# A change to a kernel

A Trainium2 kernel in raw Bass. Each change is traced through the code before it is run; then its result is given, and at the end why.

## The inputs

From the reference program:

~~~python
kernel_name = 'mk_cond_resid_d1_seqx_r4_bcbf13'
_drawn_inputs = setup_inputs
def setup_inputs(seed: int=0):
    np.random.seed(seed)
    _w = jnp.asarray
    def _rec_inputs():
        import jax
        import jax.numpy as jnp
        _rk = jax.random.key(seed)
        x = 7.22e-05 + 1 * jax.random.normal(jax.random.fold_in(_rk, 1), (16, 256, 256), jnp.float32)
        _lenS = 256 - jax.random.randint(jax.random.fold_in(_rk, 7), (16,), 0, max(1, 256 // 4) + 1, jnp.int32)
        _lenS2 = 256 - jax.random.randint(jax.random.fold_in(_rk, 8), (16,), 0, max(1, 256 // 4) + 1, jnp.int32)
        cond_512 = 0.0061147 + 1.02565 * jax.random.normal(jax.random.fold_in(_rk, 11), (16, 128), jnp.float32)
        return (x, cond_512)
    x, cond_512 = _rec_inputs()
    def _L0_cond_setup():
        import jax, jax.numpy as jnp
        import numpy as np
        import math
        HEAD_NUM = 16
        EPS = 1e-08
        def modulated_linear(x, s, aff_w, aff_b, w, b):
            style = s @ aff_w.T + aff_b
            w_mod = w[None, :, :] * style[:, None, :]
            demod = jax.lax.rsqrt(jnp.sum(w_mod * w_mod, axis=2) + EPS)
            w_mod = w_mod * demod[:, :, None]
            return jnp.einsum('bni,boi->bno', x, w_mod) + b
        key = jax.random.key(seed)
        ks = jax.random.split(key, 6)
        B, N, F, S = (8, 256, 256, 128)
        return {'x': jax.random.normal(ks[0], (B, N, F), dtype=jnp.float32), 's': jax.random.normal(ks[1], (B, S), dtype=jnp.float32), 'k_aff_w': jax.random.normal(ks[2], (F, S), dtype=jnp.float32) * 0.02, 'k_aff_b': jnp.ones((F,), dtype=jnp.float32), 'k_w': jax.random.normal(ks[3], (F, F), dtype=jnp.float32) * 0.02, 'k_b': jnp.zeros((F,), dtype=jnp.float32), 'o_aff_w': jax.random.normal(ks[4], (F, S), dtype=jnp.float32) * 0.02, 'o_aff_b': jnp.ones((F,), dtype=jnp.float32), 'o_w': jax.random.normal(ks[5], (F, F), dtype=jnp.float32) * 0.02, 'o_b': jnp.zeros((F,), dtype=jnp.float32)}
    _L0_cond_all = _L0_cond_setup()
    _L0_cond_in = {k: v for k, v in _L0_cond_all.items() if k in ('k_aff_w', 'k_aff_b', 'k_w', 'k_b', 'o_aff_w', 'o_aff_b', 'o_w', 'o_b')}
    del _L0_cond_all
    return {'x': x, 'cond_512': cond_512, 'L0_cond_k_aff_w': _L0_cond_in['k_aff_w'], 'L0_cond_k_aff_b': _L0_cond_in['k_aff_b'], 'L0_cond_k_w': _L0_cond_in['k_w'], 'L0_cond_k_b': _L0_cond_in['k_b'], 'L0_cond_o_aff_w': _L0_cond_in['o_aff_w'], 'L0_cond_o_aff_b': _L0_cond_in['o_aff_b'], 'L0_cond_o_w': _L0_cond_in['o_w'], 'L0_cond_o_b': _L0_cond_in['o_b']}
def setup_inputs(seed=0):
    import zlib
    import numpy as np
    out = dict(_drawn_inputs(seed))
    spreads = {'L0_cond_k_aff_b': (1.0, 0.2),
     'L0_cond_k_b': (0.0, 0.1),
     'L0_cond_o_aff_b': (1.0, 0.2),
     'L0_cond_o_b': (0.0, 0.1)}
    factors = {}
    for name, (base, spread) in spreads.items():
        noise = np.random.default_rng([zlib.crc32(name.encode()), seed]).standard_normal(out[name].shape)
        drawn = base * np.exp(spread * noise) if base else spread * noise
        out[name] = jnp.asarray(drawn.astype(out[name].dtype))
    for name, factor in factors.items():
        out[name] = (out[name] * factor).astype(out[name].dtype)
    return out
~~~

## The kernel

This version passes the check below. Parts that the changes do not touch are left out, as marked.

~~~python
from contextlib import ExitStack
import concourse.bass as bass
from concourse import mybir
BATCH, SEQ, FEAT, COND, HEADS = 16, 256, 256, 128, 16
DIM = FEAT // HEADS
P = 128
UNIT = 512
UNITS = BATCH * SEQ // UNIT
HALF_UNIT = UNIT // 2
BPU = UNIT // SEQ
CH = FEAT // P
PACK = P // DIM
OCTETS = UNIT // PACK
TILES = OCTETS // PACK
HT = TILES // 2
GROUPS = 4
# ... lines 17 to 39 stand in the diff
            return ctx.enter_context(nc.sbuf_tensor(name, shape, fp32))
        def pb(name, shape):
            return ctx.enter_context(nc.psum_tensor(name, shape, fp32))
        def sem(name):
            return ctx.enter_context(nc.semaphore(name))
        head = FEAT + BATCH + 2 * 2 * CH + PACK
        par = sb("par", [P, params.shape[1]])
        affine = [par[:, 0:FEAT], par[:, head:head + FEAT]]
        cond = par[:, FEAT:FEAT + BATCH]
        at = FEAT + BATCH
        affine_bias = par[:, at:at + 4].rearrange("p (m c) -> p m c", m=2)
        out_bias = par[:, at + 4:at + 8].rearrange("p (m c) -> p m c", m=2)
        block_mask = par[:, at + 8:head]
        ident = par[:, head + FEAT:head + FEAT + P]
        wT = sb("wT", [P, 2, CH, FEAT])
        w_sq = sb("w_sq", [P, 2, CH, FEAT])
        style = sb("style", [P, 2, CH, BATCH])
        style_sq = sb("style_sq", [P, 2, CH, BATCH])
        var = sb("var", [P, 2, CH, BATCH])
        root = sb("root", [P, 2, CH, BATCH])
        inv0 = sb("inv0", [P, 2, CH, BATCH])
        newton = sb("newton", [P, 2, CH, BATCH])
        newton2 = sb("newton2", [P, 2, CH, BATCH])
# ... lines 63 to 69 stand in the diff
        blocks1 = sb("blocks1", [P, PACK, OCTETS, HEADS])
        blocks2 = sb("blocks2", [P, PACK, OCTETS, DE])
        row_max = sb("row_max", [P, 2, HT, PACK])
        attn = sb("attn", [P, 2, HT, PACK, HEADS])
        k_sjc = sb("k_sjc", [P, OCTETS, DIM])
        a_stat = sb("a_stat", [P, PAD + OCTETS * STRIP])
        inv_sum = sb("inv_sum", [P, GROUPS, 2, PACK])
        mixed = sb("mixed", [P, DIM, PACK, TILES])
# ... lines 78 to 87 stand in the diff
            "p (m c b) -> p m c b", m=2, c=CH)
        k_cols = k_stat[:, PAD:].rearrange("p (n w) -> p n w", w=STRIP)[:, :, 0:HEADS]
# ... lines 90 to 97 stand in the diff
        pads_zeroed, blocks_zeroed, ones_set = sem("pads_zeroed"), sem("blocks_zeroed"), sem("ones_set")
        xs_ready = sem("xs_ready")
        k_projected = [sem(f"k_projected{c}") for c in range(CH)]
        k_evacuated = [sem(f"k_evacuated{c}") for c in range(CH)]
        k_stored = [sem(f"k_stored{c}") for c in range(CH)]
        k_sd_loaded, k_sj_loaded = sem("k_sd_loaded"), sem("k_sj_loaded")
        k_stat_ready, blocks1_ready = sem("k_stat_ready"), sem("blocks1_ready")
        blocks1_act = sem("blocks1_act")
        k_sj_copied = sem("k_sj_copied")
        blocks2_act, blocks2_pool = sem("blocks2_act"), sem("blocks2_pool")
        scored, max_ready, centered, exp_ready = sem("scored"), sem("max_ready"), sem("centered"), sem("exp_ready")
        attn_turned, a_stat_ready = sem("attn_turned"), sem("a_stat_ready")
        mix_done, inv_ready, mix_divided = sem("mix_done"), sem("inv_ready"), sem("mix_divided")
        o_stored, oT_loaded, os_ready = sem("o_stored"), sem("oT_loaded"), sem("os_ready")
        y_projected = [sem(f"y_projected{c}") for c in range(CH)]
# ... lines 113 to 118 stand in the diff
            sp.dma_start(par[:, 0:head], params[:, 0:head]).then_inc(params_loaded, 16)
            def load_w(m):
                sp.dma_start(wT[:, m], weights[m].rearrange("(c p) o -> p c o", p=P)).then_inc(weights_loaded[m], 16)
            def counts(u):
# ... lines 123 to 136 stand in the diff
                    sp.wait_ge(k_stored[c], dmas)
                wait_positive(sp, k_stat_ready, halves)
                for s in range(PACK):
                    sp.dma_start(k_sd[DIM * s:DIM * (s + 1)],
                                 k_scratch[u, s].rearrange("(h d) n -> d h n", d=DIM)).then_inc(k_sd_loaded, 16)
            def load_sj(u):
                u, _, halves, _, dmas = counts(u)
                for c in range(CH):
                    sp.wait_ge(k_stored[c], dmas)
                wait_positive(sp, k_sj_copied, u)
                sp.dma_start(k_sj[:].rearrange("p d n -> p (d n)"),
                             k_scratch[u].rearrange("s (j d) n -> (s j) (d n)", d=DIM)).then_inc(k_sj_loaded, 16)
            def turn_o(u):
                u, _, _, groups, dmas = counts(u)
                sp.wait_ge(mix_divided, groups)
                sp.dma_start(o_scratch[u].rearrange("v (h d) n -> (v h) (d n)", d=DIM),
                             mixed[:].rearrange("p d s t -> p (d s t)")).then_inc(o_stored, 16)
                sp.wait_ge(o_stored, dmas)
                wait_positive(sp, os_ready, u)
                for c in range(CH):
                    sp.dma_start(oT[:, c, :].rearrange("p (v n) -> p v n", v=PACK),
                                 o_scratch[u, :, c * P:(c + 1) * P, :].rearrange("v p n -> p v n")
                                 ).then_inc(oT_loaded, 16)
            def store_y(u):
                u, next_u, _, _, _ = counts(u)
                for c in range(CH):
                    sp.wait_ge(y_added[c], next_u)
                    sp.dma_start(y[u, c], yT[:, c, :]).then_inc(y_stored[c], 16)
            load_w(0)
            load_x(0)
            sp.dma_start(par[:, head:], params[:, head:]).then_inc(ident_loaded, 16)
# ... lines 168 to 201 stand in the diff
                for c in range(CH):
                    last = pe.matmul(style_sum[:, m, c, :], affine[m][:, c * P:(c + 1) * P], cond, start=True, stop=True)
                last.then_inc(style_summed, 1)
            def sum_var(m):
                pe.wait_ge(style_squared, m + 1)
                pe.wait_ge(w_squared, m + 1)
                for c in range(CH):
                    for i in range(CH):
                        last = pe.matmul(var_sum[:, m, c, :], w_sq[:, m, i, c * P:(c + 1) * P], style_sq[:, m, i, :],
                                         start=(i == 0), stop=(i == CH - 1))
                last.then_inc(var_summed, 1)
            def project(u, c):
                pe.wait_ge(xs_ready, u + 1)
                for i in range(CH):
                    last = pe.matmul(proj[c][:], wT[:, 0, i, c * P:(c + 1) * P], xs[:, i, :],
                                     start=(i == 0), stop=(i == CH - 1))
                last.then_inc(k_projected[c], 1)
            def finish(u, c):
                pe.wait_ge(os_ready, u + 1)
                for i in range(CH):
                    last = pe.matmul(proj[c][:], wT[:, 1, i, c * P:(c + 1) * P], os_[:, i, :],
                                     start=(i == 0), stop=(i == CH - 1))
                last.then_inc(y_projected[c], 1)
# ... lines 225 to 232 stand in the diff
                        for strip in range(4):
                            n = (h * HT + t) * PACK + 2 * strip + half
                            col = PAD + n * STRIP - half * PAD
                            last = pe.matmul(score[h][STRIP * strip:STRIP * (strip + 1), t], k_stat[:, col:col + STRIP],
                                             blocks1[:, :, n, :], start=(half == 0), stop=(half == 1))
                last.then_inc(scored, 1)
            def turn(u, h):
                pe.wait_ge(exp_ready, 2 * u + h + 1)
                wait_positive(pe, a_stat_ready, 2 * u + h - 1)
                for t in range(HT):
                    last = pe.transpose(turned[h][:, t].rearrange("p s h -> p (s h)"),
                                        attn[:, h, t].rearrange("p s j -> p (s j)"), ident)
                last.then_inc(attn_turned, 1)
            def mix_values(u, h):
# ... lines 247 to 249 left out
                for k in range(2):
                    g = 2 * h + k
                    wait_positive(pe, mix_divided, GROUPS * u + g - 1)
                    for t in range(2):
                        for half in range(2):
                            for strip in range(4):
                                n = (2 * g + t) * PACK + 2 * strip + half
                                col = PAD + n * STRIP - half * PAD
                                last = pe.matmul(mix[g % 2][STRIP * strip:STRIP * (strip + 1), t], a_stat[:, col:col + STRIP],
                                                 blocks2[:, :, n, :], start=(half == 0), stop=(half == 1))
                    last.then_inc(mix_done, 1)
# ... lines 261 to 264 left out
            for u in range(AHEAD):
                for c in range(CH):
                    wait_positive(pe, k_evacuated[c], u)
                    project(u, c)
                    if (u, c) == (0, 0):
                        pe.wait_ge(ident_loaded, 16)
# ... lines 271 to 278 stand in the diff
                    if ahead:
# ... lines 280 to 302 stand in the diff
            def styles(m):
                dve.wait_ge(style_summed, m + 1)
                for c in range(CH):
                    dve.tensor_scalar(style[:, m, c, :], style_sum[:, m, c, :], affine_bias[:, m, c:c + 1], None,
                                      ALU.add).then_inc(style_ready, 1)
                dve.wait_ge(style_ready, CH * (m + 1))
                dve.tensor_tensor(style_sq[:, m], style[:, m], style[:, m], ALU.mult).then_inc(style_squared, 1)
            def square_w(m):
                dve.wait_ge(weights_loaded[m], 16)
                dve.tensor_tensor(w_sq[:, m], wT[:, m], wT[:, m], ALU.mult).then_inc(w_squared, 1)
            def demodulation(m):
                dve.wait_ge(var_summed, m + 1)
                dve.tensor_scalar(var[:, m], var_sum[:, m], EPS, None, ALU.add).then_inc(var_ready, 1)
# ... lines 316 to 318 left out
                dve.tensor_tensor(newton[:, m], inv0[:, m], inv0[:, m], ALU.mult).then_inc(demod_step, 1)
                dve.wait_ge(demod_step, 4 * m + 2)
                dve.tensor_tensor(newton2[:, m], newton[:, m], var[:, m], ALU.mult).then_inc(demod_step, 1)
                dve.wait_ge(demod_step, 4 * m + 3)
                dve.tensor_scalar(newton[:, m], newton2[:, m], -0.5, 1.5, ALU.mult, ALU.add).then_inc(demod_step, 1)
                dve.wait_ge(demod_step, 4 * m + 4)
                dve.tensor_tensor(demod[:, m], newton[:, m], inv0[:, m], ALU.mult).then_inc(demod_ready, 1)
# ... lines 326 to 337 stand in the diff
                wait_positive(dve, scored, 2 * u + h - 1)
                n0 = h * OCTETS // 2
                dve.tensor_copy(k_cols[:, n0:n0 + OCTETS // 2, :],
                                 k_sd[:, :, n0:n0 + OCTETS // 2].rearrange("p h n -> p n h")).then_inc(k_stat_ready, 1)
            def spread1(u, h, terms=PACK):
                dve.wait_ge(k_stat_ready, 2 * u + h + 1)
                wait_positive(dve, scored, 2 * u + h - 1)
                n0 = h * OCTETS // 2
                for s in range(terms):
                    last = dve.tensor_scalar(blocks1[:, s, n0:n0 + OCTETS // 2, :], k_cols[:, n0:n0 + OCTETS // 2, :],
                                             block_mask[:, s:s + 1], None, ALU.mult)
                last.then_inc(blocks1_ready, 1)
            def center(u, h):
                dve.wait_ge(scored, 2 * u + h + 1)
                dve.tensor_reduce(row_max[:, h], score[h][:], AX.X, ALU.max).then_inc(max_ready, 1)
                dve.wait_ge(max_ready, 2 * u + h + 1)
                wait_positive(dve, attn_turned, 2 * u + h - 1)
                dve.tensor_tensor(attn[:, h].rearrange("p t s j -> p (t s) j"), score[h][:].rearrange("p t s j -> p (t s) j"),
                                  row_max[:, h].rearrange("p t s -> p (t s)").unsqueeze(2).to_broadcast([P, HT * PACK, HEADS]),
                                  ALU.subtract).then_inc(centered, 1)
            def divide(u, g):
                dve.wait_ge(mix_done, GROUPS * u + g + 1)
                dve.reciprocal(inv_sum[:, g], mix[g % 2][:, :, :, DIM]).then_inc(inv_ready, 1)
# ... lines 361 to 367 stand in the diff
            def scale_o(u):
                dve.wait_ge(oT_loaded, CH * 16 * (u + 1))
                for c in range(CH):
                    wait_positive(dve, y_projected[c], u)
                for i in range(CH):
                    for b in range(BPU):
                        dst = os_[:, i, :].rearrange("p (v r) -> p v r", v=PACK)[:, :, b * OCTETS // 2:(b + 1) * OCTETS // 2]
                        src = oT[:, i, :].rearrange("p (v r) -> p v r", v=PACK)[:, :, b * OCTETS // 2:(b + 1) * OCTETS // 2]
                        last = dve.tensor_scalar(dst, src, style[:, 1, i, bass.ds(BPU * u + b, 1)], None, ALU.mult)
                last.then_inc(os_ready, 1)
            styles(0)
            square_w(0)
            scale_x(0)
            demodulation(0)
            styles(1)
# ... lines 383 to 395 stand in the diff
                    spread_stat(u + 1, 0)
# ... lines 397 to 404 stand in the diff
                    spread_stat(u + 1, 1)
# ... lines 406 to 418 stand in the diff
            pool.memset(blocks2[:], 0.0).then_inc(blocks_zeroed, 1)
            pool.memset(a_stat[:], 0.0).then_inc(pads_zeroed, 1)
            pool.wait_ge(params_loaded, 16)
            pool.wait_ge(blocks_zeroed, 2)
            pool.wait_ge(pads_zeroed, 2)
            for s in range(PACK):
                pool.tensor_copy(blocks2[:, s, :, DIM], block_mask[:, s:s + 1].to_broadcast([P, OCTETS])
                                 ).then_inc(ones_set, 1)
            def spread2(u, h):
                pool.wait_ge(k_sj_copied, u + 1)
                wait_positive(pool, mix_done, GROUPS * u + 2 * h - 2)
                n0 = h * OCTETS // 2
                for s in range(ACT_TERMS, PACK):
                    last = pool.tensor_tensor(blocks2[:, s, n0:n0 + OCTETS // 2, 0:DIM],
                                              k_sjc[:, n0:n0 + OCTETS // 2, :],
                                              block_mask[:, s:s + 1].unsqueeze(2).to_broadcast([P, OCTETS // 2, DIM]),
                                              ALU.mult)
                last.then_inc(blocks2_pool, 1)
            def add_x(u):
                for c in range(CH):
                    pool.wait_ge(y_evacuated[c], u + 1)
                    y_view = yT[:, c, :].rearrange("p (v r) -> p v r", v=PACK)
                    pool.tensor_tensor(y_view, y_view, xT[:, u, c, :].rearrange("p (r v) -> p v r", v=PACK),
# ... lines 442 to 459 stand in the diff
                act.wait_ge(var_ready, m + 1)
                act.activation(root[:, m], var[:, m], ACT.Sqrt).then_inc(root_ready, 1)
# ... lines 462 to 472 stand in the diff
                act.activation(attn[:, h], attn[:, h], ACT.Exp, scale=SCALE).then_inc(exp_ready, 1)
            def copy_turned(u, h):
                act.wait_ge(attn_turned, 2 * u + h + 1)
                wait_positive(act, mix_done, GROUPS * u + 2 * h - 2)
                n0 = h * OCTETS // 2
                act.activation(a_cols[:, n0:n0 + OCTETS // 2, :], turned[h][:].rearrange("p t v h -> p (t v) h"),
                               ACT.Copy).then_inc(a_stat_ready, 1)
            def copy_sj(u):
                act.wait_ge(k_sj_loaded, 16 * (u + 1))
                wait_positive(act, blocks2_act, 2 * u)
                wait_positive(act, blocks2_pool, 2 * u)
# ... lines 484 to 491 stand in the diff
                n0 = h * OCTETS // 2
                for s in range(ACT_TERMS):
                    last = act.activation(blocks2[:, s, n0:n0 + OCTETS // 2, 0:DIM],
                                          k_sjc[:, n0:n0 + OCTETS // 2, :],
                                          ACT.Copy, scale=block_mask[:, s:s + 1])
                last.then_inc(blocks2_act, 1)
            def evacuate_y(u, c):
                act.wait_ge(y_projected[c], u + 1)
                wait_positive(act, y_stored[c], 16 * u)
                for b in range(BPU):
                    q = BPU * u + b
                    half = slice(b * OCTETS // 2, (b + 1) * OCTETS // 2)
                    last = act.activation(yT[:, c, :].rearrange("p (v r) -> p v r", v=PACK)[:, :, half],
# ... lines 505 to 512 stand in the diff
                                          ACT.Copy, scale=block_mask[:, s:s + 1])
                last.then_inc(blocks1_act, 1)
            roots(0)
            for c in range(CH):
# ... lines 517 to 563 stand in the diff
    import concourse.bacc as bacc
    from concourse.bass_utils import run_bass_kernel_spmd
    fp32 = mybir.dt.float32
    x_in = np.ascontiguousarray(np.asarray(x).reshape(UNITS, UNIT, CH, P).transpose(0, 2, 3, 1))
    def column(v):
        return np.asarray(v).reshape(CH, P).T
    mask = np.repeat(np.eye(PACK, dtype=np.float32), DIM, axis=0)
    params = np.ascontiguousarray(np.concatenate([
        np.asarray(L0_cond_k_aff_w).T, np.asarray(cond_512).T,
        column(L0_cond_k_aff_b), column(L0_cond_o_aff_b), column(L0_cond_k_b), column(L0_cond_o_b),
        mask, np.asarray(L0_cond_o_aff_w).T, np.eye(P, dtype=np.float32)], axis=1))
    weights = np.ascontiguousarray(np.stack([np.asarray(L0_cond_k_w).T, np.asarray(L0_cond_o_w).T]))
# ... lines 576 to 583 stand in the diff
~~~

## The check

Each version is built for the chip and then run in the instruction-level simulator with its race detector on. The run must end, and the outputs must be finite and agree with the reference within bounds. A version can fail by a data race, a semaphore race, a deadlock, NaN or inf, wrong values, a read of memory that it has not written, or a refusal by the build. The simulator fills memory that was never written with NaN and refuses most reads of bytes that still belong to an earlier tile. The race detector takes semaphore waits and drains, with what follows from them, as order. Queue order serves between TensorE's matmuls and transposes, except in the row-tile case below; on another engine it does not order a compute instruction's write after an earlier compute instruction's read, whatever the distance. It also counts as data races, when nothing orders them, two engines on one PSUM bank and 32-partition quadrant, reads included; two matmuls from different row tiles of one tiling mode into one bank and quadrant; and two Pool instructions in which different Q7 cores both read or both write the same 16 partitions, the cores being counted from each operand's start partition. A wait on an engine's compute instruction covers its earlier compute instructions. Most reads of SBUF or PSUM bytes last written under another tensor's name are refused, padding included.

## Change 1, to the kernel above

~~~diff
--- before.py
+++ after.py
@@ -17,23 +17,25 @@
 STRIP = 32
 PAD = DIM
 DE = DIM + 1
-EARLY = 5
-AHEAD = 3
-PEEL = 2
+EARLY_X = 6
+AHEAD = 4
+LAST = UNITS - 1
 EPS = 1e-8
 SCALE = 1.0 / float(DIM) ** 0.5
 FIRST_TERMS = 5
+SHARED = ((0, 0), (0, 1), (1, 1))
 ACT_TERMS = 4
 def wait_positive(engine, semaphore, value):
     if not isinstance(value, int) or value > 0:
         engine.wait_ge(semaphore, value)
-def build(nc, x, params, weights, y):
+def build(nc, x, params, weights, y, y_last):
     fp32 = mybir.dt.float32
     ALU = mybir.AluOpType
     ACT = mybir.ActivationFunctionType
     AX = mybir.AxisListType
     k_scratch = nc.dram_tensor("k_scratch", (UNITS, PACK, FEAT, OCTETS), fp32, kind="Internal").ap()
     o_scratch = nc.dram_tensor("o_scratch", (UNITS, PACK, FEAT, OCTETS), fp32, kind="Internal").ap()
+    o_last = nc.dram_tensor("o_last", (2, PACK, FEAT, OCTETS // 2), fp32, kind="Internal").ap()
     ctx = ExitStack()
     with ctx:
         def sb(name, shape):
@@ -63,7 +65,7 @@
         demod = sb("demod", [P, 2, CH, BATCH])
         xT = sb("xT", [P, UNITS, CH, UNIT])
         xs = sb("xs", [P, CH, UNIT])
-        kT = sb("kT", [P, CH, UNIT])
+        kT = sb("kT", [P, AHEAD, CH, UNIT])
         k_sd = sb("k_sd", [P, HEADS, OCTETS])
         k_sj = sb("k_sj", [P, DIM, OCTETS])
         k_stat = sb("k_stat", [P, PAD + OCTETS * STRIP])
@@ -78,10 +80,16 @@
         oT = sb("oT", [P, CH, UNIT])
         os_ = sb("os", [P, CH, UNIT])
         yT = sb("yT", [P, CH, UNIT])
+        x_last = sb("x_last", [P, CH, UNIT])
         proj = [pb(f"proj{c}", [P, UNIT]) for c in range(CH)]
         score = [pb(f"score{h}", [P, HT, PACK, HEADS]) for h in range(2)]
         turned = [pb(f"turned{h}", [P, HT, PACK, HEADS]) for h in range(2)]
         mix = [pb(f"mix{g}", [P, 2, PACK, DE]) for g in range(2)]
+        mixed_halves = mixed[:].rearrange("p d s t -> p (d s t)").rearrange("p (a d s t) -> p a d s t", a=2, d=DIM, s=PACK)
+        y_banks = [[proj[c][:, 0:HALF_UNIT] for c in range(CH)],
+                   [score[c][:].rearrange("p t s j -> p (t s j)")[:, 0:HALF_UNIT] for c in range(CH)]]
+        def half_view(buffer, h, c):
+            return buffer[:, c, h * HALF_UNIT:(h + 1) * HALF_UNIT].rearrange("p (v n) -> p v n", v=PACK)
         style_sum = turned[0][:, 0].rearrange("p s h -> p (s h)")[:, 0:2 * CH * BATCH].rearrange(
             "p (m c b) -> p m c b", m=2, c=CH)
         var_sum = turned[1][:, 0].rearrange("p s h -> p (s h)")[:, 0:2 * CH * BATCH].rearrange(
@@ -90,8 +98,7 @@
         a_cols = a_stat[:, PAD:].rearrange("p (n w) -> p n w", w=STRIP)[:, :, 0:HEADS]
         params_loaded, ident_loaded = sem("params_loaded"), sem("ident_loaded")
         weights_loaded = [sem(f"weights_loaded{m}") for m in range(2)]
-        x_loaded = [sem(f"x_loaded{u}") for u in range(EARLY)]
-        x_rest_loaded = sem("x_rest_loaded")
+        x_loaded = [sem(f"x_loaded{u}") for u in range(UNITS)]
         style_summed, style_ready, style_squared = sem("style_summed"), sem("style_ready"), sem("style_squared")
         w_squared, var_summed, var_ready = sem("w_squared"), sem("var_summed"), sem("var_ready")
         root_ready, demod_step, demod_ready = sem("root_ready"), sem("demod_step"), sem("demod_ready")
@@ -113,6 +120,10 @@
         y_evacuated = [sem(f"y_evacuated{c}") for c in range(CH)]
         y_added = [sem(f"y_added{c}") for c in range(CH)]
         y_stored = [sem(f"y_stored{c}") for c in range(CH)]
+        halves_stored = [sem(f"half{h}_stored") for h in range(2)]
+        halves_loaded = [sem(f"half{h}_loaded") for h in range(2)]
+        x_biased, halves_scaled, halves_finished = sem("x_biased"), sem("halves_scaled"), sem("halves_finished")
+        halves_added, y_last_stored = sem("halves_added"), sem("y_last_stored")
         block = ctx.enter_context(nc.Block())
         @block.sync
         def _(sp):
@@ -123,14 +134,7 @@
                 values = (u, u + 1, 2 * u, GROUPS * (u + 1), 16 * (u + 1))
                 return values if isinstance(u, int) else tuple(sp.snap(sp.to_reg(v)) for v in values)
             def load_x(u):
-                early = isinstance(u, int) and u < EARLY
-                if not early:
-                    wait_positive(sp, x_rest_loaded, 16 * (u - EARLY) if isinstance(u, int) else
-                                  sp.snap(sp.to_reg(16 * (u - EARLY))))
-                source = x[u] if isinstance(u, int) else x[bass.ds(u, 1)].rearrange("u c p t -> (u c) p t")
-                target = xT[:, u] if isinstance(u, int) else xT[:, bass.ds(u, 1)].rearrange("p u c t -> p (u c) t")
-                sp.dma_start(target, source.rearrange("c p t -> p c t")
-                             ).then_inc(x_loaded[u] if early else x_rest_loaded, 16)
+                sp.dma_start(xT[:, u], x[u].rearrange("c p t -> p c t")).then_inc(x_loaded[u], 16)
             def load_sd(u):
                 u, _, halves, _, dmas = counts(u)
                 for c in range(CH):
@@ -168,34 +172,51 @@
             load_x(1)
             load_w(1)
             load_x(2)
+            load_x(3)
             load_sd(0)
             load_sj(0)
-            load_x(3)
+            load_x(4)
             load_sd(1)
             load_sj(1)
-            load_x(4)
+            load_x(5)
             load_sd(2)
-            def unit(u, load=True, sd=True, sj=True):
-                if load:
-                    load_x(u + AHEAD + 1)
+            def unit(u, sd=True):
                 turn_o(u - 1)
-                if sj:
-                    load_sj(u + 1)
+                load_sj(u + 1)
                 if not isinstance(u, int) or u > 1:
                     store_y(u - 2)
                 if sd:
                     load_sd(u + 2)
-            for u in range(1, PEEL):
+            for u in range(1, UNITS - EARLY_X + 1):
+                load_x(u + EARLY_X - 1)
                 unit(u)
-            with sp.Fori(PEEL, UNITS - AHEAD - 1) as u:
+            with sp.Fori(UNITS - EARLY_X + 1, LAST - 1) as u:
                 unit(u)
-            for u in range(UNITS - AHEAD - 1, UNITS):
-                unit(u, load=False, sd=u + 2 < UNITS, sj=u + 1 < UNITS)
-            turn_o(UNITS - 1)
-            store_y(UNITS - 2)
-            store_y(UNITS - 1)
-            for c in range(CH):
-                sp.wait_ge(y_stored[c], 16 * UNITS)
+            unit(LAST - 1, sd=False)
+            def store_half(h):
+                sp.wait_ge(mix_divided, GROUPS * LAST + 2 * (h + 1))
+                sp.dma_start(o_last[h].rearrange("v (h d) n -> (v h) (d n)", d=DIM),
+                             mixed_halves[:, h].rearrange("p d s t -> p (d s t)")).then_inc(halves_stored[h], 16)
+            def load_half(h):
+                sp.wait_ge(halves_stored[h], 16)
+                for c in range(CH):
+                    sp.dma_start(half_view(oT, h, c), o_last[h, :, c * P:(c + 1) * P, :].rearrange("v p n -> p v n")
+                                 ).then_inc(halves_loaded[h], 16)
+            turn_o(LAST - 1)
+            store_half(0)
+            sp.wait_ge(os_ready, LAST)
+            load_half(0)
+            store_y(LAST - 2)
+            store_half(1)
+            load_half(1)
+            store_y(LAST - 1)
+            for h in range(2):
+                for c in range(CH):
+                    sp.wait_ge(halves_added, CH * h + c + 1)
+                    sp.dma_start(y_last[h, c], yT[:, c, h * HALF_UNIT:(h + 1) * HALF_UNIT]).then_inc(y_last_stored, 16)
+            for c in range(CH):
+                sp.wait_ge(y_stored[c], 16 * LAST)
+            sp.wait_ge(y_last_stored, 16 * 2 * CH)
         @block.tensor
         def _(pe):
             def sum_style(m):
@@ -225,8 +246,8 @@
             def scores(u, h):
                 pe.wait_ge(k_stat_ready, 2 * u + h + 1)
                 pe.wait_ge(blocks1_ready, 2 * u + h + 1)
-                if isinstance(u, int) and u == 0:
-                    pe.wait_ge(blocks1_act, h + 1)
+                if isinstance(u, int) and (u, h) in SHARED:
+                    pe.wait_ge(blocks1_act, SHARED.index((u, h)) + 1)
                 wait_positive(pe, centered, 2 * u + h - 1)
                 for t in range(HT):
                     for half in range(2):
@@ -271,8 +292,7 @@
                         sum_style(1)
                 if u == 0:
                     sum_var(1)
-            def unit(u, ahead=True):
-                behind = not isinstance(u, int) or u > 0
+            def unit(u, ahead=False):
                 scores(u, 0)
                 scores(u, 1)
                 for c in range(CH):
@@ -280,23 +300,35 @@
                         pe.wait_ge(k_evacuated[c], u + AHEAD)
                         wait_positive(pe, y_evacuated[c], u - 1)
                         project(u + AHEAD, c)
+                    else:
+                        pe.wait_ge(k_evacuated[c], UNITS)
+                        pe.wait_ge(y_evacuated[c], u - 2)
+                        finish(u - 2, c)
                     turn(u, c)
                 mix_values(u, 0)
                 mix_values(u, 1)
-                if behind:
+                if ahead and 0 < u < AHEAD - 1:
                     for c in range(CH):
-                        pe.wait_ge(k_evacuated[c], u + AHEAD + 1 if ahead else UNITS)
+                        pe.wait_ge(k_evacuated[c], u + AHEAD + 1)
                         wait_positive(pe, y_evacuated[c], u - 1)
                         finish(u - 1, c)
-            for u in range(PEEL):
+            for u in range(AHEAD):
+                unit(u, ahead=True)
+            with pe.Fori(AHEAD, UNITS) as u:
                 unit(u)
-            with pe.Fori(PEEL, UNITS - AHEAD) as u:
-                unit(u)
-            for u in range(UNITS - AHEAD, UNITS):
-                unit(u, ahead=False)
-            for c in range(CH):
-                pe.wait_ge(y_evacuated[c], UNITS - 1)
-                finish(UNITS - 1, c)
+            for c in range(CH):
+                pe.wait_ge(y_evacuated[c], LAST - 1)
+                finish(LAST - 1, c)
+            for h in range(2):
+                pe.wait_ge(halves_scaled, h + 1)
+                for c in range(CH):
+                    if h == 0:
+                        pe.wait_ge(y_evacuated[c], LAST)
+                    for i in range(CH):
+                        last = pe.matmul(y_banks[h][c], wT[:, 1, i, c * P:(c + 1) * P],
+                                         os_[:, i, h * HALF_UNIT:(h + 1) * HALF_UNIT],
+                                         start=(i == 0), stop=(i == CH - 1))
+                    last.then_inc(halves_finished, 1)
         @block.vector
         def _(dve):
             dve.memset(k_stat[:], 0.0).then_inc(pads_zeroed, 1)
@@ -326,12 +358,11 @@
             def scale_x(u):
                 for c in range(CH):
                     wait_positive(dve, k_projected[c], u)
-                early = isinstance(u, int) and u < EARLY
-                dve.wait_ge(x_loaded[u] if early else x_rest_loaded, 16 if early else 16 * (u - EARLY + 1))
+                dve.wait_ge(x_loaded[u], 16)
                 for i in range(CH):
                     for b in range(BPU):
                         last = dve.tensor_scalar(xs[:, i, b * SEQ:(b + 1) * SEQ], xT[:, u, i, b * SEQ:(b + 1) * SEQ],
-                                                 style[:, 0, i, bass.ds(BPU * u + b, 1)], None, ALU.mult)
+                                                 style[:, 0, i, BPU * u + b:BPU * u + b + 1], None, ALU.mult)
                 last.then_inc(xs_ready, 1)
             def spread_stat(u, h):
                 dve.wait_ge(k_sd_loaded, PACK * 16 * (u + 1))
@@ -361,7 +392,9 @@
                 dve.wait_ge(inv_ready, GROUPS * u + g + 1)
                 if g == 0:
                     wait_positive(dve, o_stored, 16 * u)
-                dve.tensor_tensor(mixed[:, :, :, 2 * g:2 * g + 2].rearrange("p d s t -> p t s d"),
+                tiles = (mixed_halves[:, g // 2, :, :, 2 * (g % 2):2 * (g % 2) + 2] if isinstance(u, int) and u == LAST
+                         else mixed[:, :, :, 2 * g:2 * g + 2])
+                dve.tensor_tensor(tiles.rearrange("p d s t -> p t s d"),
                                   mix[g % 2][:, :, :, 0:DIM],
                                   inv_sum[:, g].unsqueeze(3).to_broadcast([P, 2, PACK, DIM]),
                                   ALU.mult).then_inc(mix_divided, 1)
@@ -383,13 +416,23 @@
             square_w(1)
             scale_x(1)
             demodulation(1)
-            scale_x(2)
+            for u in range(2, AHEAD):
+                scale_x(u)
             dve.wait_ge(blocks_zeroed, 1)
             for h in range(2):
                 spread_stat(0, h)
                 spread1(0, h, FIRST_TERMS)
             scale_x(AHEAD)
-            def unit(u, ahead=True, spread=True):
+            center(0, 0)
+            center(0, 1)
+            spread_stat(1, 0)
+            spread1(1, 0)
+            spread_stat(1, 1)
+            spread1(1, 1, FIRST_TERMS)
+            for g in range(GROUPS):
+                divide(0, g)
+            scale_x(AHEAD + 1)
+            def unit(u, ahead=False, spread=True):
                 center(u, 0)
                 center(u, 1)
                 if spread:
@@ -397,8 +440,7 @@
                     spread1(u + 1, 0)
                 divide(u, 0)
                 divide(u, 1)
-                if not isinstance(u, int) or u > 0:
-                    scale_o(u - 1)
+                scale_o(u - 1)
                 divide(u, 2)
                 divide(u, 3)
                 if spread:
@@ -406,13 +448,34 @@
                     spread1(u + 1, 1)
                 if ahead:
                     scale_x(u + AHEAD + 1)
-            for u in range(PEEL):
+            for u in range(1, AHEAD - 1):
+                unit(u, ahead=True)
+            with dve.Fori(AHEAD - 1, LAST) as u:
                 unit(u)
-            with dve.Fori(PEEL, UNITS - AHEAD - 1) as u:
-                unit(u)
-            for u in range(UNITS - AHEAD - 1, UNITS):
-                unit(u, ahead=False, spread=u < UNITS - 1)
-            scale_o(UNITS - 1)
+            unit(LAST, spread=False)
+            for c in range(CH):
+                dve.wait_ge(y_projected[c], LAST)
+                dve.wait_ge(y_stored[c], 16 * LAST)
+            dve.wait_ge(x_biased, 2 * CH)
+            for h in range(2):
+                dve.wait_ge(halves_loaded[h], 16 * CH)
+                for i in range(CH):
+                    for b in range(BPU):
+                        rows = slice(b * OCTETS // 4, (b + 1) * OCTETS // 4)
+                        last = dve.tensor_scalar(half_view(os_, h, i)[:, :, rows], half_view(oT, h, i)[:, :, rows],
+                                                 style[:, 1, i, BPU * LAST + b:BPU * LAST + b + 1], None, ALU.mult)
+                last.then_inc(halves_scaled, 1)
+            for h in range(2):
+                for c in range(CH):
+                    dve.wait_ge(halves_finished, CH * h + c + 1)
+                    for b in range(BPU):
+                        rows = slice(b * OCTETS // 4, (b + 1) * OCTETS // 4)
+                        last = dve.scalar_tensor_tensor(
+                            half_view(yT, h, c)[:, :, rows],
+                            y_banks[h][c].rearrange("p (v n) -> p v n", v=PACK)[:, :, rows],
+                            demod[:, 1, c, BPU * LAST + b:BPU * LAST + b + 1], half_view(x_last, h, c)[:, :, rows],
+                            ALU.mult, ALU.add)
+                    last.then_inc(halves_added, 1)
         @block.gpsimd
         def _(pool):
             pool.memset(blocks1[:], 0.0).then_inc(blocks_zeroed, 1)
@@ -442,18 +505,18 @@
                                        ALU.add).then_inc(y_added[c], 1)
             for h in range(2):
                 spread2(0, h)
-            def unit(u, ahead, behind):
-                if ahead:
-                    spread2(u + 1, 0)
-                    spread2(u + 1, 1)
-                if behind:
+            def unit(u):
+                spread2(u + 1, 0)
+                spread2(u + 1, 1)
+            for u in range(AHEAD):
+                unit(u)
+                if 0 < u < AHEAD - 1:
                     add_x(u - 1)
-            for u in range(PEEL):
-                unit(u, True, u > 0)
-            with pool.Fori(PEEL, UNITS - 1) as u:
-                unit(u, True, True)
-            unit(UNITS - 1, False, True)
-            add_x(UNITS - 1)
+            with pool.Fori(AHEAD, LAST) as u:
+                unit(u)
+                add_x(u - 2)
+            add_x(LAST - 2)
+            add_x(LAST - 1)
         @block.scalar
         def _(act):
             def roots(m):
@@ -462,11 +525,11 @@
                 act.wait_ge(demod_ready, m + 1)
             def evacuate_k(u, c):
                 act.wait_ge(k_projected[c], u + 1)
-                wait_positive(act, k_stored[c], 16 * u)
+                wait_positive(act, k_stored[c], 16 * (u - AHEAD + 1))
                 for b in range(BPU):
                     q = BPU * u + b
-                    last = act.activation(kT[:, c, b * SEQ:(b + 1) * SEQ], proj[c][:, b * SEQ:(b + 1) * SEQ], ACT.Identity,
-                                          bias=out_bias[:, 0, c:c + 1], scale=demod[:, 0, c, bass.ds(q, 1)])
+                    last = act.activation(kT[:, u % AHEAD, c, b * SEQ:(b + 1) * SEQ], proj[c][:, b * SEQ:(b + 1) * SEQ], ACT.Identity,
+                                          bias=out_bias[:, 0, c:c + 1], scale=demod[:, 0, c, q:q + 1])
                 last.then_inc(k_evacuated[c], 1)
             def exponent(u, h):
                 act.wait_ge(centered, 2 * u + h + 1)
@@ -484,8 +547,9 @@
                 act.activation(k_sjc[:], k_sj[:].rearrange("p d n -> p n d"), ACT.Copy).then_inc(k_sj_copied, 1)
             def store_k(u, c):
                 act.wait_ge(k_evacuated[c], u + 1)
+                wait_positive(act, k_stored[c], 16 * u)
                 act.dma_start(k_scratch[u, :, c * P:(c + 1) * P, :].rearrange("s p n -> p s n"),
-                              kT[:, c, :].rearrange("p (s n) -> p s n", s=PACK)).then_inc(k_stored[c], 16)
+                              kT[:, u % AHEAD, c, :].rearrange("p (s n) -> p s n", s=PACK)).then_inc(k_stored[c], 16)
             def spread2(u, h):
                 act.wait_ge(k_sj_copied, u + 1)
                 wait_positive(act, mix_done, GROUPS * u + 2 * h - 2)
@@ -505,8 +569,9 @@
                                           proj[c][:].rearrange("p (v r) -> p v r", v=PACK)[:, :, half], ACT.Identity,
                                           bias=out_bias[:, 1, c:c + 1], scale=demod[:, 1, c, bass.ds(q, 1)])
                 last.then_inc(y_evacuated[c], 1)
-            def spread1_first(h):
-                act.wait_ge(k_stat_ready, h + 1)
+            def spread1_share(u, h):
+                act.wait_ge(k_stat_ready, 2 * u + h + 1)
+                wait_positive(act, scored, 2 * u + h - 1)
                 n0 = h * OCTETS // 2
                 for s in range(FIRST_TERMS, PACK):
                     last = act.activation(blocks1[:, s, n0:n0 + OCTETS // 2, :], k_cols[:, n0:n0 + OCTETS // 2, :],
@@ -517,47 +582,59 @@
                 evacuate_k(0, c)
                 store_k(0, c)
             roots(1)
-            for c in range(CH):
-                evacuate_k(1, c)
+            for u in (1, 2):
+                for c in range(CH):
+                    evacuate_k(u, c)
             act.wait_ge(k_sd_loaded, PACK * 16)
             for c in range(CH):
                 store_k(1, c)
             act.wait_ge(blocks_zeroed, 1)
-            spread1_first(0)
-            for c in range(CH):
-                evacuate_k(2, c)
+            spread1_share(0, 0)
+            spread1_share(0, 1)
+            for c in range(CH):
                 store_k(2, c)
-            spread1_first(1)
+            for c in range(CH):
+                evacuate_k(3, c)
+                store_k(3, c)
             act.wait_ge(pads_zeroed, 2)
             act.wait_ge(ones_set, PACK)
             copy_sj(0)
             for h in range(2):
                 spread2(0, h)
-            def unit(u, ahead=True, spread=True):
+            def unit(u, ahead=False, spread=True):
                 exponent(u, 0)
                 exponent(u, 1)
                 for c in range(CH):
                     if ahead:
                         evacuate_k(u + AHEAD, c)
+                    else:
+                        evacuate_y(u - 2, c)
                     copy_turned(u, c)
                 if ahead:
                     for c in range(CH):
                         store_k(u + AHEAD, c)
+                    if u == 0:
+                        spread1_share(1, 1)
                 if spread:
                     copy_sj(u + 1)
                     spread2(u + 1, 0)
                     spread2(u + 1, 1)
-                if not isinstance(u, int) or u > 0:
+                if ahead and 0 < u < AHEAD - 1:
                     for c in range(CH):
                         evacuate_y(u - 1, c)
-            for u in range(PEEL):
+            for u in range(AHEAD):
+                unit(u, ahead=True)
+            with act.Fori(AHEAD, LAST) as u:
                 unit(u)
-            with act.Fori(PEEL, UNITS - AHEAD) as u:
-                unit(u)
-            for u in range(UNITS - AHEAD, UNITS):
-                unit(u, ahead=False, spread=u < UNITS - 1)
-            for c in range(CH):
-                evacuate_y(UNITS - 1, c)
+            unit(LAST, spread=False)
+            act.wait_ge(x_loaded[LAST], 16)
+            for h in range(2):
+                for c in range(CH):
+                    act.activation(half_view(x_last, h, c).rearrange("p v (s t) -> p s t v", s=PACK),
+                                   xT[:, LAST, c, :].rearrange("p (s a t v) -> p a s t v", s=PACK, a=2, v=PACK)[:, h],
+                                   ACT.Identity, bias=out_bias[:, 1, c:c + 1]).then_inc(x_biased, 1)
+            for c in range(CH):
+                evacuate_y(LAST - 1, c)
 def kernel(x, cond_512, L0_cond_k_aff_w, L0_cond_k_aff_b, L0_cond_k_w, L0_cond_k_b,
            L0_cond_o_aff_w, L0_cond_o_aff_b, L0_cond_o_w, L0_cond_o_b):
     import numpy as np
@@ -576,8 +653,10 @@
     nc = bacc.Bacc("TRN2", target_bir_lowering=False, num_devices=1)
     arrays = {"x_in": x_in, "params": params, "weights": weights}
     aps = [nc.dram_tensor(name, a.shape, fp32, kind="ExternalInput").ap() for name, a in arrays.items()]
-    y = nc.dram_tensor("y", (UNITS, CH, P, UNIT), fp32, kind="ExternalOutput").ap()
-    build(nc, *aps, y)
+    y = nc.dram_tensor("y", (LAST, CH, P, UNIT), fp32, kind="ExternalOutput").ap()
+    y_last = nc.dram_tensor("y_last", (2, CH, P, HALF_UNIT), fp32, kind="ExternalOutput").ap()
+    build(nc, *aps, y, y_last)
     result = run_bass_kernel_spmd(nc, [arrays], core_ids=[0])
-    out = result.results[0]["y"].reshape(UNITS, FEAT, PACK, PACK, TILES)
-    return np.ascontiguousarray(out.transpose(0, 3, 4, 2, 1)).reshape(BATCH, SEQ, FEAT)
+    out = result.results[0]["y"].reshape(LAST, FEAT, PACK, PACK, TILES).transpose(0, 3, 4, 2, 1)
+    last = result.results[0]["y_last"].reshape(2, FEAT, PACK, PACK, HT).transpose(3, 0, 4, 2, 1)
+    return np.concatenate([out.reshape(-1, FEAT), last.reshape(-1, FEAT)]).reshape(BATCH, SEQ, FEAT)
~~~

### Trace

1. The hunks in order.
 - Constants: `AHEAD` becomes 4, `LAST` 7, `EARLY_X` 6, and `SHARED` is added. UNITS = 8, HT = 4.
 - DRAM: `o_last` and output `y_last` are new, and `y` shrinks to 7 units.
 - SBUF: `kT` becomes a ring of 4 and `x_last` is new. `mixed_halves`, `y_banks` (proj and score banks) and `half_view` are views.
 - Semaphores: one `x_loaded` per unit, plus the `halves_*`, `x_biased` and `y_last_stored` names.
 - SP: reordered loads, and a half-by-half tail.
 - PE: four units of projection ahead, `finish(u - 2)` from unit 4, and a half tail.
 - DVE: unit 0 is written out in the prologue; scale and `scalar_tensor_tensor` tails are new.
 - Pool: `add_x(u - 2)` from unit 4.
 - ACT: ring index, extra wait in `store_k`, `spread1_share`, `x_last` writes.
 - Host: two outputs are joined.

2. Index coverage. PE projects 0..3, then `u + AHEAD` gives 4..7. `finish` covers 0,1 (u=1,2), 2..5 (Fori 4..7), then 6, and the halves are unit 7. ACT `evacuate_y` covers 0,1, then 2,3,4 (Fori 4..6), 5 in `unit(LAST)`, then 6. Pool adds 0,1, then 2,3,4, then 5,6, and spreads 1..4, then 5..7. SP stores y 0..4 in units 2..6, then 5, 6; `load_sd` reaches 7 at u=5 and `load_sj` 7 at u=6; x 0..5, then 6, 7. DVE `scale_x` covers 0..3, 4, 5, then 6 and 7. Nothing is missed or doubled.

3. Does the kT ring get overwritten early? `evacuate_k(4)` writes slot 0 after `k_stored[c] >= 16*(4-4+1)` = 16, which is store 0; `evacuate_k(7)` needs 64, store 3. Could two stores in flight fill one count? `store_k` now has `wait_positive(act, k_stored[c], 16 * u)`, so store u is issued only after u stores have landed. The counts stay exact for SP's waits too.

4. Prologue deadlock? DVE `scale_x(3)` needs `k_projected >= 3`; project(2) needs `k_evacuated >= 2`. ACT evacuates 1 and 2 before its wait on `k_sd_loaded`, so DVE reaches `spread_stat(0, h)`. ACT's shares (0,0),(0,1) need `k_stat_ready` 1 and 2, both ahead of `scale_x(4)`. ACT then evacuates 3, and project(4) needs `k_evacuated >= 4`. `x_loaded[5]` lies behind `load_sj(1)`, needing `k_sj_copied >= 1`; `copy_sj(0)` itself waits only for `load_sj(0)`. `load_sd(2)` needs `k_stat_ready >= 4`, given by the prologue's `spread_stat(1, 1)`, itself fed by `load_sd(1)`. No cycle.

5. The shared `blocks1` terms. ACT increments `blocks1_act` for (0,0),(0,1),(1,1), and `SHARED.index(...) + 1` yields 1,2,3. Can DVE's full `spread1(1, 0)` collide with ACT's share (0,0)? `spread_stat(1, 0)` waits `scored >= 1`; those scores waited `blocks1_act >= 1`. For share (1,1), ACT waits `scored >= 2` before writing half 1, and DVE's `spread_stat(2, 1)` waits `scored >= 4`, whose matmuls waited for count 3. That also covers ACT's reads of `k_cols`. DVE writes terms 0..4 of (1,1) and ACT writes 5..7: disjoint bytes.

6. Unit 1 on PE: project(5) needs `xs_ready >= 6`, from the prologue's `scale_x(AHEAD + 1)`. `finish(0)` needs `k_evacuated >= 6` (ACT unit 1) and `os_ready >= 1` (DVE unit 1, between its divides). In unit 3, project(7) waits `y_evacuated >= 2`, given at the end of ACT unit 2. Proj banks are therefore free at every write.

7. Steady trip u=4. PE `finish(2)` waits `k_evacuated >= 8`, `y_evacuated >= 2` and `os_ready >= 3` (DVE unit 3). ACT `evacuate_y(2)` needs `y_stored >= 32`, and SP unit 3 issues `store_y(1)`, fed by Pool's u=2. Does DVE's `scale_o(3)` wait backwards? It needs `y_projected >= 3`, which is finish(2), issued in PE unit 4 before the mixes. For u=5, `store_y(2)` needs Pool's `add_x(2)` after `spread2(5)`, and `load_sj(5)` precedes that store on SP. `load_sd(6)` follows the store and needs `k_stat_ready >= 12` from DVE unit 4, whose input `load_sd(5)` went out in SP unit 3. This advances.

8. Tail on SP. `turn_o(6)` waits `mix_divided >= 28`, then `o_stored >= 112`. DVE `divide(7, 0)` waits `o_stored >= 112`, so the changed layout of `mixed` cannot overwrite unit 6's bytes. `store_half(0)` waits 30 and `store_half(1)` waits 32; the halves are disjoint blocks of 512 elements. Is `oT` still being read when `load_half(0)` writes? `sp.wait_ge(os_ready, LAST)` closes that, since `scale_o(6)` is the seventh increment. The DRAM reads wait on `halves_stored[h]` reaching 16. Each `halves_loaded[h]` receives 2×16 and is waited at 32, the full sum.

9. Tail cycles. ACT `evacuate_y(6)` needs `y_stored >= 96`, store 5, which follows `load_half(0)`; that needs only DVE unit 7 work. `store_y(6)` follows `load_half(1)`. DVE then waits `y_projected >= 7` and `y_stored >= 112`: all precede its own tail and none depends on it.

10. Tail banks. `y_banks[0][c]` is proj[c], after `y_evacuated[c] >= 7`. `y_banks[1][c]` is score[c], last read by `center(7, c)`; PE waits `halves_scaled >= 2`, a later DVE instruction, which covers the read. DVE reads a bank only after its own `halves_finished` count, while PE writes another bank. `os_` is free by `y_projected >= 7`, and the second half's writes miss the columns PE reads. `yT` is free by `y_stored >= 112`. The new starts are full-height matmuls with start on the first, so each clears its own bank.

11. Operands. `scalar_tensor_tensor` takes one PSUM tensor, one SBUF tensor and a `[P,1]` demod; the Trainium skill's PSUM page allows VectorE one PSUM tensor input. `demod` was written by DVE, but ACT waited `demod_ready` and DVE waits `x_biased`, so the read is ordered. The ACT view has three free dims, s, t, v (8,4,8) on both sides. `x_last` is fully written by four ACT instructions, counted `2 * CH`, behind `x_loaded[LAST]`.

12. Layout. Token = s*64 + T*8 + v with T = 4a + t. `mixed_halves[:, g // 2, ..., 2 * (g % 2)...]` gives n' = s*4 + t. Batch b is s in 4b..4b+3, so rows b*16..b*16+15, matching `OCTETS // 4`. The x view `(s a t v)` agrees, and the host transpose (3,0,4,2,1) gives s,a,t,v,feature. The sum is demod*proj + (x + bias), as before up to rounding.

13. Space: growth is 12 KiB for `kT` and 4 KiB for `x_last`; the total is about 185 KiB of 208. PSUM tensors are unchanged. Semaphores grow by eleven names.

14. Nothing found breaks an order or a value. The riskiest new access is the tail's write into score banks and `oT`; `halves_scaled` and `os_ready >= LAST` close those. The forecast is a pass, with residual risk in the unprinted lines and in the long wait chain.

Verdict before the run: it passes the check (chance of passing: 88 in 100).

### Result

The version passed the check.

## Why change 1 passed

A near version failed with a semaphore race:

~~~text
SemaphoreRace: SP (I-76) waits for semaphore $129 k_stored0 >= 32, which can be met by Activation (I-1934) (incremented it to 32) and also by Activation (I-1947) (incremented it to 48): on hardware the wait may pass after either.
~~~

From that version to this one:

~~~diff
--- before.py
+++ after.py
@@ -24,4 +24,5 @@
 SCALE = 1.0 / float(DIM) ** 0.5
 FIRST_TERMS = 5
+SHARED = ((0, 0), (0, 1), (1, 1))
 ACT_TERMS = 4
 def wait_positive(engine, semaphore, value):
@@ -246,6 +247,6 @@
                 pe.wait_ge(k_stat_ready, 2 * u + h + 1)
                 pe.wait_ge(blocks1_ready, 2 * u + h + 1)
-                if isinstance(u, int) and u + h < 3 and (u, h) != (1, 0):
-                    pe.wait_ge(blocks1_act, h + 1 + u)
+                if isinstance(u, int) and (u, h) in SHARED:
+                    pe.wait_ge(blocks1_act, SHARED.index((u, h)) + 1)
                 wait_positive(pe, centered, 2 * u + h - 1)
                 for t in range(HT):
@@ -547,4 +548,5 @@
             def store_k(u, c):
                 act.wait_ge(k_evacuated[c], u + 1)
+                wait_positive(act, k_stored[c], 16 * u)
                 act.dma_start(k_scratch[u, :, c * P:(c + 1) * P, :].rearrange("s p n -> p s n"),
                               kT[:, u % AHEAD, c, :].rearrange("p (s n) -> p s n", s=PACK)).then_inc(k_stored[c], 16)
~~~

The easiest place to break was `k_stored[c]`. In the old kernel `evacuate_k(u, c)` waited for `16 * u`, so store u could not be issued until all earlier stores had landed. The `kT` ring relaxes that wait to `16 * (u - AHEAD + 1)`, which is not positive for u = 1 and 2 and so emits nothing.

ACT issues `store_k(1, c)` for both c and later `store_k(2, c)` on the same semaphore. The near version had no wait on `k_stored[c]` between these two stores. Its message says SP's `k_stored0 >= 32` can be met by Activation (I-1934), reaching 32, or (I-1947), reaching 48. Each store adds 16, so these are stores 1 and 2, and the SP wait is one of those for unit 1.

The Trainium skill's DMA page gives the mechanism. A DMA's 16 increments come from engines that finish independently, so two DMAs in flight on one semaphore can fill the count before the earlier one has landed. SP could then load `k_scratch[1]` too soon.

This version adds `wait_positive(act, k_stored[c], 16 * u)` inside `store_k`. Store 2 is issued only at a full 32, so the count is exact for SP and for the ring reuse.

The `SHARED` edit changes no needed wait. The old condition gave 1, 2 and 3 for the same pairs, plus a redundant wait for 3 at (2, 0).

The trace in hindsight. The forecast was right. Step 3 decided it: it asked whether two stores in flight could fill one count, and closed that with the line the near version lacks.

Step 7 holds if its "For u=5" is read as ACT's trip 5, whose `evacuate_y(3)` needs `store_y(2)`; SP itself issues `store_y(2)`, `load_sj(5)` and `load_sd(6)` in `unit(4)`.

Step 9 is false at "that needs only DVE unit 7 work": `divide(7, 1)` waits `mix_done >= 30`, which needs PE's mixes and ACT's `copy_turned`; no cycle results.

The eleven added semaphores hold on recount; the printed SBUF tensors add up to about 183 KiB per partition, slightly under step 13's "about 185".

The run settles the unprinted lines and the long wait chain for the simulator only; no chip run is shown. Step 14 names both as its residual risk.

To carry over. When a buffer becomes a ring and the wait before refilling it is relaxed, check whether that wait also kept two DMAs that share a completion semaphore from being in flight together, and find the line that now does so.
